# A change to a kernel

A Trainium2 kernel in raw Bass for eight cores. Each change is traced through the code before it is run; then its result is given, and at the end why.

## The inputs

From the reference program:

~~~python
kernel_name = 'mk_prb_d2_jaxref_r8_879a21'
~~~

The reference program's inputs, by name, type and shape, before any split over the cores:

~~~text
L0_attn_inputs: float32 [4, 512, 512]
L0_attn_conv_w: float32 [3, 512, 384]
L0_attn_conv_b: float32 [384]
L0_attn_wq: float32 [128, 16, 64]
L0_attn_bq: float32 [16, 64]
L0_attn_wk: float32 [128, 16, 64]
L0_attn_bk: float32 [16, 64]
L0_attn_wv: float32 [128, 16, 64]
L0_attn_bv: float32 [16, 64]
L0_attn_wo: float32 [16, 64, 128]
L0_attn_bo: float32 [128]
L0_attn_proj_w: float32 [128, 512]
L0_attn_proj_b: float32 [512]
L0_ffn_W_base: float32 [512, 512]
L0_ffn_b_base: float32 [512]
L0_ffn_W_router: float32 [8, 512]
L0_ffn_A_stack: float32 [8, 16, 512]
L0_ffn_B_stack: float32 [8, 512, 16]
L1_attn_wq: float32 [512, 512]
L1_attn_bq: float32 [512]
L1_attn_wk: float32 [512, 512]
L1_attn_bk: float32 [512]
L1_attn_wv: float32 [512, 512]
L1_attn_bv: float32 [512]
L1_attn_wl: float32 [512, 512]
L1_attn_bl: float32 [512]
L1_ffn_qweight_gu: uint32 [64, 2752]
L1_ffn_qzeros_gu: uint32 [4, 344]
L1_ffn_scales_gu: float32 [4, 2752]
L1_ffn_g_idx_gu: int32 [512]
L1_ffn_qweight_down: uint32 [172, 512]
L1_ffn_qzeros_down: uint32 [10, 64]
L1_ffn_scales_down: float32 [10, 512]
L1_ffn_g_idx_down: int32 [1376]
~~~

## The kernel

This version passes the check below. Parts that the changes do not touch are left out, as marked.

~~~python
import math
from contextlib import ExitStack
import concourse.bass as bass
from concourse import mybir
F32 = mybir.dt.float32
BF16 = mybir.dt.bfloat16
U32 = mybir.dt.uint32
U16 = mybir.dt.uint16
U8 = mybir.dt.uint8
I32 = mybir.dt.int32
ALU = mybir.AluOpType
ACT = mybir.ActivationFunctionType
AX_X = mybir.AxisListType.X
P = 128
CORES = 8
BATCH, SEQ, D = 4, 512, 512
L = BATCH * SEQ // CORES
HALVES = SEQ // L
NT = L // P
KD = D // P
EPS = 1e-5
TAPS = 3
LC = L + TAPS - 1
NTC = -(-LC // P)
W = 128
H0, DH0 = 16, 64
HG = 4
NHG = H0 // HG
NBLK = L // P
STEPS = NHG * NBLK
NPAIR = H0 * DH0 // P
NE, RANK = 8, 16
ER = NE * RANK
AR = ER + NE
LORA_SCALE = 32.0 / RANK
N_CONV = TAPS * KD * 3 * W
CONV_LOAD = 3 * 3 * W
N_CONV_LOADS = N_CONV // CONV_LOAD
R_WQ = 0
R_WK = R_WQ + H0 * DH0
R_WV = R_WK + H0 * DH0
R_AR = R_WV + H0 * DH0
R_BASE = R_AR + KD * AR
R_WO = R_BASE + KD * D
R_PROJ = R_WO + NPAIR * W
R_B = R_PROJ + D
N_REST = R_B + D
REST_LOADS = [(R_WQ, R_WK), (R_WK, R_WV), (R_WV, R_AR), (R_AR, R_BASE), (R_BASE, R_WO), (R_WO, R_PROJ), (R_PROJ, N_REST)]
H1, DH1 = 32, 16
N_W1 = 3 * KD * D
STAGE = 92 * 1024
KEYS_AT = 32768 + 4096 + 4096 + 16384
QPARTS = (0, 0, 0, 1, 1, 2)
KPARTS = (0, 1, 2, 0, 1, 0)
KS = len(QPARTS) * DH1
HPT = P // DH1
NQ = D // P
NQK = 2 * NQ
TPG = 4
NG = P // TPG
NCH = NT
HB = NG // 2
OB = 4
OA = NG // OB
INTER = 1376
FT = -(-INTER // P)
NPACK = 8
G_GU, G_D = D // P, INTER // P
GU_COLS = 2 * FT * P
GU_ROW = GU_COLS + GU_COLS // NPACK
D_ROW = D + D // NPACK
N_INDEX = KD + FT
C_SHIFT, C_LOW, C_ONES, C_GROUP, N_CONTROL = N_INDEX, N_INDEX + 1, N_INDEX + 2, N_INDEX + 3, N_INDEX + 4
B_CONV, B_Q, B_K, B_V, B_O, B_Q1, B_K1 = 0, 3, 11, 19, 27, 28, 32
N_BF = 36
def spread(ap, n):
    return ap.unsqueeze(2).broadcast_to([ap.shape[0], ap.shape[1], n])
def by_place(ap):
    return ap.rearrange("p (c q g) -> p c q g", q=TPG, g=NG)
def by_token(ap):
    return ap.rearrange("p (c g q) -> p c q g", q=TPG, g=NG)
def carrier_of(nc, ctx, name):
    s = ctx.enter_context(nc.semaphore(name))
    return lambda eng: eng.sem_inc(s, 1)
SIZE = {F32: 4, BF16: 2, U32: 4, I32: 4}
SBUF_FIRST = 16512
class Sbuf:
    def __init__(self, nc):
        self.nc, self.next = nc, SBUF_FIRST
    def __call__(self, name, shape, dt, offset):
        return self.nc.alloc_sbuf_tensor_at(name, shape, dt, offset=offset)
    def bytes_of(self, shape, dt):
        return -(-math.prod(shape[1:]) * SIZE[dt] // 32) * 32
    def small(self, name, shape, dt=F32):
        t = self(name, shape, dt, self.next)
        self.next += self.bytes_of(shape, dt)
        return t
    def room(self, size):
        first = self.next
        self.next += size
        return first
    def row(self, offset, shapes):
        made = []
        for name, shape, dt in shapes:
            made.append(self(name, shape, dt, offset))
            offset += self.bytes_of(shape, dt)
        return made
def layer0(nc, ctx, at, ps, x, w_conv_in, w_rest_in, bias_f, proj_b, base_b, ident, ident_bf, causal, iota8,
           w1_in, gu_packed_in, gu_scales, gu_zeros, index_rows, d_packed_in, d_table, index_in, keep):
    x1, idf, w_conv, xin, w1, gu, idx, w1_loaded, w, dpk, sh, bf = (keep[n] for n in "x1 idf w_conv xin w1 gu idx w1_loaded w_rest dpk sh bf".split())
    def sem(name):
        return ctx.enter_context(nc.semaphore(name))
    sb = at.small
    CHUNKS = [slice(c, min(c + 512, GU_COLS)) for c in range(0, GU_COLS, 512)]
    EARLY_CHUNKS = 2
    CHUNK_AFTER = {2: 2, 4: 3, 6: 4, 7: 5}
    pk, zt = at.row(at.stage + KEYS_AT, (("pk", [P, KD, GU_COLS // 4], U32), ("zt", [P, 2, GU_COLS // 4], U32)))
    xT, conv, kh, prob, probT, qh, vh, a, har, hT, brow = at.row(at.stage, (
        ("xT", [P, KD, LC], F32), ("conv", [P, 3, L], F32), ("kh", [P, NPAIR, 2, L], F32), ("prob", [P, 3, HG * P], F32),
        ("probT", [P, 2, HG * P], F32), ("qh", [P, NPAIR, L], F32), ("vh", [P, NBLK, H0 * DH0], F32), ("a", [P, L], F32),
        ("har", [P, NT, AR], F32), ("hT", [P, L], F32), ("brow", [P, D], F32)))
    o, brow2, neg = at.row(at.stage + KEYS_AT + 6 * GU_COLS, (("o", [P, NPAIR, L], F32), ("brow2", [P, D], F32), ("neg", [P, HG * P], BF16)))
    tab, = at.row(at.stage + 4 * (KD * LC + 3 * L + 2 * NPAIR * L), (("tab", [P, GU_COLS], F32),))
    ir, near, same, wrapped, chosen = at.row(at.stage + 4 * (KD * LC + 3 * L + 2 * NPAIR * L + 3 * HG * P + 2 * HG * P + NPAIR * L), (
        ("ir", [P, P], I32), ("near", [P, P], F32), ("same", [P, P], F32), ("wrapped", [P, P], F32), ("chosen", [P, P], F32)))
    idb = sb("idb", [P, P], BF16)
    io8 = sb("io8", [P, NT * NE])
    gf = sb("gf", [P, N_INDEX])
    gn = sb("gn", [P, N_INDEX])
    mx = sb("mx", [P, 3, HG])
    nmx = sb("nmx", [P, 3, HG])
    sums = sb("sums", [P, 3, HG])
    rsum = sb("rsum", [P, 3, HG])
    stats = sb("stats", [P, NTC, 6])
    mv = sb("mv", [P, NTC, 2])
    veps = sb("veps", [P, NTC])
    rstd = sb("rstd", [P, NTC])
    mhalf = sb("mhalf", [P, NTC])
    rmx = sb("rmx", [P, NT])
    rp = sb("rp", [P, NT, NE])
    rs = sb("rs", [P, NT])
    top = sb("top", [P, NT, 8])
    topi = sb("topi", [P, NT, 8], U32)
    topf = sb("topf", [P, NT, 8])
    wsel = sb("wsel", [P, NT, 2])
    eq = sb("eq", [P, 2, NT, NE])
    comb = sb("comb", [P, NT, NE])
    MM, SC, PT, AV, BASE = 0, 2, 4, 5, 6
    CONV = (MM, MM + 1, BASE)
    XT = SC
    CHOICE = ((XT, XT + 1, XT + 2, XT + 3), (MM, MM + 1, BASE, BASE + 1))
    carry = carrier_of(nc, ctx, "carrier")
    const_in, brow_in, ident_in, index_loaded = (sem(n) for n in "const_in brow_in ident_in index_loaded".split())
    conv_in = [sem(f"conv_in{n}") for n in range(N_CONV_LOADS)]
    rest_in = [sem(f"rest_in{n}") for n in range(len(REST_LOADS))]
    x_in = [sem(f"x_in{t}") for t in range(NTC)]
    res_in, packed_in = sem("res_in"), [sem(f"packed_in{k}") for k in range(KD)]
    gu_in = [sem(f"gu_in{k}") for k in range(KD)]
    rows_in, tab_in, choice_chain, chosen_ready = (sem(n) for n in "rows_in tab_in choice_chain chosen_ready".split())
    chunk_full, chunk_out = sem("chunk_full"), sem("chunk_out")
    zeroed, kh_zeroed, mhalf_set, brow_ready = sem("zeroed"), sem("kh_zeroed"), sem("mhalf_set"), sem("brow_ready")
    index_chain, index_ready, gu_nib, gu_z_turned, gu_z_split, gu_sum = (
        sem(n) for n in "index_chain index_ready gu_nib gu_z_turned gu_z_split gu_sum".split())
    gu_made, base_read = keep["gu_made"], sem("base_read")
    st_done, mv_done, ve_ready, rstd_ready, xn_ready = (sem(n) for n in "st_done mv_done ve_ready rstd_ready xn_ready".split())
    xt_done, xT_act, xT_dve = sem("xt_done"), sem("xT_act"), sem("xT_dve")
    conv_full, conv_ready = sem("conv_full"), sem("conv_ready")
    q_full, k_full, v_full, ar_full = sem("q_full"), sem("k_full"), sem("v_full"), sem("ar_full")
    q_ready, k_even_ready, k_odd_ready, v_ready, har_ready = sem("q_ready"), sem("k_even_ready"), sem("k_odd_ready"), sem("v_ready"), sem("har_ready")
    router_exp, router_chain, comb_ready = sem("router_exp"), sem("router_chain"), sem("comb_ready")
    sc_full, mx_ready, nmx_ready, exp_done = sem("sc_full"), sem("mx_ready"), sem("nmx_ready"), sem("exp_done")
    rsum_ready, prob_ready, tr_full, probT_ready = sem("rsum_ready"), sem("prob_ready"), sem("tr_full"), sem("probT_ready")
    av_done, o_ready, wo_done = sem("av_done"), sem("o_ready"), sem("wo_done")
    hT_full, hT_ready, a_ready = sem("hT_full"), sem("hT_ready"), sem("a_ready")
    res_ready, base_full, x1_ready, st1_done = sem("res_ready"), keep["base_full"], sem("x1_ready"), keep["st1_done"]
    N_CONST = 4
    S_ROUTER = (1, 2, 3, 4, 5, 6)
    R_STEPS = 13
    S_BASE = (5, 7)
    I_STEPS = 4
    S_RESIDUAL = 4
    D_FIRST = 4 * R_AR // (4 * D_ROW)
    D_SECOND = 4 * R_WO // (4 * D_ROW)
    AHEAD = 2
    gi, shift_gu, low, ones = sh[:, 0:N_INDEX], *(sh[:, n:n + 1].bitcast(U32) for n in (C_SHIFT, C_LOW, C_ONES))
    def gu_nibbles(dve, k):
        dve.wait_ge(packed_in[k], 16)
        dve.tensor_scalar(pk[:, k, :], pk[:, k, :], shift_gu, low, ALU.logical_shift_right, ALU.bitwise_and).then_inc(gu_nib, 1)
    def gu_turned(dve, k):
        z = gu[:, k, GU_COLS:GU_ROW].bitcast(U32)
        dve.wait_ge(gu_in[k], 16)
        dve.tensor_scalar(z, z, ones, None, ALU.bitwise_xor).then_inc(gu_z_turned, 1)
    def gu_split(dve, k):
        zv = gu[:, k, GU_COLS:GU_ROW].bitcast(U32).rearrange("p (b n) -> p b n", b=2 * FT)
        halves = zt[:, k % 2, :].rearrange("p (b h n) -> p b h n", b=2 * FT, h=2)
        dve.wait_ge(gu_z_turned, k + 1)
        if k >= 2:
            dve.wait_ge(gu_sum, k - 1)
        dve.tensor_scalar(halves[:, :, 0, :], zv, low, None, ALU.bitwise_and).then_inc(gu_z_split, 1)
        dve.tensor_scalar(halves[:, :, 1, :], zv, 4, low, ALU.logical_shift_right, ALU.bitwise_and).then_inc(gu_z_split, 1)
    def gu_summed(dve, k):
        dve.wait_ge(gu_nib, k + 1)
        dve.wait_ge(gu_z_split, 2 * k + 2)
        v = pk[:, k, :].bitcast(U16)
        dve.tensor_tensor(v, v, zt[:, k % 2, :].bitcast(U16), ALU.add).then_inc(gu_sum, 1)
    def gu_scaled(dve, k, half):
        c = slice(half * GU_COLS // 2, (half + 1) * GU_COLS // 2)
        dve.wait_ge(gu_sum, k + 1)
        dve.wait_ge(chunk_out, KD * (len(CHUNKS) // 2 - 1, len(CHUNKS) - 1)[half] + k + 1)
        v = gu[:, k, c]
        dve.scalar_tensor_tensor(v, pk[:, k, :].bitcast(U8)[:, c], 16.0, v, ALU.subtract, ALU.mult).then_inc(gu_made, 1)
    def mm_bank(use, hg=0):
        n = {"q": 3 * hg + (hg > 0), "k": 3 * hg + 1 + (hg > 0), "v": 3 * hg + 2 + (hg > 0), "ar": 3, "hT": 3 * NHG + 1, "wo": 3 * NHG + 2}[use]
        return MM + n % 2
    def tile_rows(t):
        return min(P, LC - t * P)
    def on_sync(sp):
        def packed(k):
            sp.dma_start(pk[:, k, :], gu_packed_in[:, k * GU_COLS // 4:(k + 1) * GU_COLS // 4]).then_inc(packed_in[k], 16)
        for t in (0, 2):
            sp.dma_start(xin[0:tile_rows(t), t, :], x[t * P:t * P + tile_rows(t), :]).then_inc(x_in[t], 16)
        for k in range(KD // 2, KD):
            sp.dma_start(tab[P // KD * k:P // KD * k + G_GU, :], gu_scales).then_inc(tab_in, 16)
        sp.dma_start(idf[:], ident).then_inc(ident_in, 16)
        sp.dma_start(w_conv[:, 0:CONV_LOAD], w_conv_in[:, 0:CONV_LOAD]).then_inc(conv_in[0], 16)
        for n in range(1, N_CONV_LOADS):
            c = slice(n * CONV_LOAD, (n + 1) * CONV_LOAD)
            sp.dma_start(w_conv[:, c], w_conv_in[:, c]).then_inc(conv_in[n], 16)
            packed(n - 1)
        sp.dma_start(bf[:], bias_f).then_inc(const_in, 16)
        sp.dma_start(idb[:], ident_bf).then_inc(const_in, 16)
        sp.dma_start(neg[:], causal).then_inc(const_in, 16)
        sp.dma_start(io8[:], iota8).then_inc(const_in, 16)
        def rest(n):
            c = slice(*REST_LOADS[n])
            sp.dma_start(w[:, c], w_rest_in[:, c]).then_inc(rest_in[n], 16)
        rest(0)
        rest(1)
        packed(KD - 1)
        for n in range(2, len(REST_LOADS)):
            rest(n)
        sp.wait_ge(conv_full, 3)
        for n in range(3):
            c = slice(n * KD * D, (n + 1) * KD * D)
            sp.dma_start(w1[:, c], w1_in[:, c]).then_inc(w1_loaded[n], 16)
        sp.dma_start(x1[:], x[1:1 + L, :].rearrange("(t p) d -> p t d", p=P)).then_inc(res_in, 16)
        sp.dma_start(brow[:], bass.AP(proj_b.tensor, 0, [[0, P], [1, D]])).then_inc(brow_in, 16)
        sp.dma_start(brow2[:], bass.AP(base_b.tensor, 0, [[0, P], [1, D]])).then_inc(brow_in, 16)
        sp.dma_start(dpk[:].rearrange("p n c -> p (n c)"), d_packed_in).then_inc(keep["dpk_in"], 16)
    def on_pool(pool):
        def choose():
            def step(n, ins):
                ins.then_inc(choice_chain, 1)
                pool.wait_ge(choice_chain, n)
            group = sh[:, C_GROUP:C_GROUP + 1].bitcast(F32)
            pool.wait_ge(rows_in, 16)
            step(1, pool.tensor_copy(near[:], ir[:]))
            step(2, pool.tensor_scalar(near[:], near[:], float(-G_GU), float(G_GU - 1), ALU.max, ALU.min))
            pool.wait_ge(index_loaded, 16)
            pool.tensor_scalar(same[:], near[:], group, None, ALU.is_equal)
            step(3, pool.tensor_scalar(wrapped[:], near[:], float(G_GU), group, ALU.add, ALU.is_equal))
            pool.tensor_tensor(chosen[:], same[:], wrapped[:], ALU.add).then_inc(chosen_ready, 1)
        def gather(k):
            pool.indirect_dma_start(gu[:, k, GU_COLS:GU_ROW], None, gu_zeros, bass.IndirectOffsetOnAxis(idx[:, k:k + 1], 0)).then_inc(gu_in[k], 16)
        pool.memset(mv[:], 0.0).then_inc(zeroed, 1)
        pool.memset(mhalf[:], -0.5).then_inc(mhalf_set, 1)
        pool.wait_ge(mhalf_set, 1)
        choose()
        for n, c in enumerate((slice(0, 1), slice(1, NTC))):
            pool.wait_ge(ve_ready, n + 1)
            pool.tensor_tensor(rstd[:, c], veps[:, c], mhalf[:, c], ALU.pow).then_inc(rstd_ready, 1)
        pool.wait_ge(index_ready, 1)
        for k in range(KD):
            gather(k)
        pool.wait_ge(xn_ready, NTC)
        for half in range(2):
            pool.memset(kh[half * DH0:(half + 1) * DH0, :, 1 - half, :], 0.0).then_inc(kh_zeroed, 1)
            pool.wait_ge(kh_zeroed, half + 1)
        for s in range(STEPS):
            pool.wait_ge(rsum_ready, s + 1)
            pv = prob[:, s % 3, :].rearrange("p (h k) -> p h k", h=HG)
            pool.tensor_tensor(pv, pv, spread(rsum[:, s % 3, :], P), ALU.mult).then_inc(prob_ready, 1)
            if s == S_RESIDUAL:
                pool.wait_ge(brow_in, 32)
                pool.tensor_tensor(brow[:], brow[:], brow2[:], ALU.add).then_inc(brow_ready, 1)
                pool.wait_ge(brow_ready, 1)
                pool.wait_ge(res_in, 16)
            if S_RESIDUAL <= s < S_RESIDUAL + NT:
                t = s - S_RESIDUAL
                pool.tensor_tensor(x1[:, t, :], x1[:, t, :], brow[:], ALU.add).then_inc(res_ready, 1)
        pool.wait_ge(v_full, NHG)
        for n in range(D_FIRST):
            pool.indirect_dma_start(keep["d"][:, n, :], None, d_table, bass.IndirectOffsetOnAxis(idx[:, KD + n:KD + n + 1], 0)).then_inc(keep["d_in"], 16)
        pool.wait_ge(base_read, 1)
        for n in range(D_FIRST, D_SECOND):
            pool.indirect_dma_start(keep["d"][:, n, :], None, d_table, bass.IndirectOffsetOnAxis(idx[:, KD + n:KD + n + 1], 0)).then_inc(keep["d_in"], 16)
    def on_act(act):
        def spread_out(n):
            c = CHUNKS[n]
            for k in range(KD):
                act.wait_ge(chunk_full, KD * n + k + 1)
                act.activation(gu[:, k, c], ps[:, CHOICE[n % 2 if n < EARLY_CHUNKS else 0][k], 0:c.stop - c.start], ACT.Copy).then_inc(chunk_out, 1)
        def bias(col, r=slice(0, P)):
            return bf[r, col:col + 1]
        def queries(hg):
            act.wait_ge(q_full, hg + 1)
            for hp in range(2):
                act.activation(qh[:, 2 * hg + hp, :], ps[:, mm_bank("q", hg), hp * L:(hp + 1) * L], ACT.Identity,
                               bias=bias(B_Q + 2 * hg + hp)).then_inc(q_ready, 1)
        def even_keys(hg):
            act.wait_ge(k_full, hg + 1)
            r = slice(0, DH0)
            for hp in range(2):
                act.activation(kh[r, 2 * hg + hp, 0, :], ps[r, mm_bank("k", hg), hp * L:(hp + 1) * L], ACT.Identity,
                               bias=bias(B_K + 2 * hg + hp, r)).then_inc(k_even_ready, 1)
        def exps(s):
            act.wait_ge(nmx_ready, s + 1)
            if s >= 3:
                act.wait_ge(tr_full, s - 2)
            for h in range(HG):
                e = act.activation(prob[:, s % 3, h * P:(h + 1) * P], ps[:, SC + s % 2, h * P:(h + 1) * P], ACT.Exp,
                                   bias=nmx[:, s % 3, h:h + 1], scale=DH0 ** -0.5, accum_out=sums[:, s % 3, h:h + 1])
            e.then_inc(exp_done, 1)
        def outputs(hg):
            act.wait_ge(av_done, NBLK * (hg + 1))
            for hp in range(2):
                act.activation(o[:, 2 * hg + hp, :], ps[:, AV, hp * L:(hp + 1) * L], ACT.Identity,
                               bias=bias(B_V + 2 * hg + hp)).then_inc(o_ready, 1)
        act.dma_start(xin[0:tile_rows(1), 1, :], x[P:P + tile_rows(1), :]).then_inc(x_in[1], 16)
        act.dma_start(ir[:], index_rows).then_inc(rows_in, 16)
        act.dma_start(sh[:], index_in).then_inc(index_loaded, 16)
        for k in range(KD // 2):
            act.dma_start(tab[P // KD * k:P // KD * k + G_GU, :], gu_scales).then_inc(tab_in, 16)
        for n in range(EARLY_CHUNKS):
            spread_out(n)
        for k in range(0, KD, 2):
            act.wait_ge(xt_done, k + 1)
            act.activation(xT[:, k, :], ps[:, XT + k, 0:LC], ACT.Copy).then_inc(xT_act, 1)
        for n in range(EARLY_CHUNKS, len(CHUNKS)):
            spread_out(n)
        act.wait_ge(const_in, 16 * N_CONST)
        for m in range(3):
            act.wait_ge(conv_full, m + 1)
            act.activation(conv[:, m, :], ps[:, CONV[m], 0:L], ACT.Identity, bias=bias(B_CONV + m)).then_inc(conv_ready, 1)
        act.wait_ge(kh_zeroed, 2)
        queries(0)
        even_keys(0)
        act.wait_ge(ar_full, 1)
        act.activation(har[:], ps[:, mm_bank("ar"), 0:NT * AR].rearrange("p (t n) -> p t n", t=NT), ACT.Copy).then_inc(har_ready, 1)
        queries(1)
        even_keys(1)
        for s in range(STEPS + 3):
            if s < STEPS:
                exps(s)
            if s % NBLK == 0 and s // NBLK + AHEAD < NHG:
                queries(s // NBLK + AHEAD)
                even_keys(s // NBLK + AHEAD)
            if s % NBLK == 0 and s >= 4:
                outputs((s - 4) // NBLK)
            if s == S_ROUTER[0] + 1:
                act.wait_ge(router_chain, 2)
                act.activation(rp[:], rp[:], ACT.Exp).then_inc(router_exp, 1)
            if s == STEPS:
                act.wait_ge(hT_full, 1)
                act.activation(hT[:], ps[:, mm_bank("hT"), 0:L], ACT.Copy).then_inc(hT_ready, 1)
        act.wait_ge(wo_done, 1)
        act.activation(a[:], ps[:, mm_bank("wo"), 0:L], ACT.Identity, bias=bias(B_O)).then_inc(a_ready, 1)
    def on_dve(dve):
        def norm():
            def stats_of(t):
                dve.wait_ge(x_in[t], 16)
                dve.bn_stats(stats[0:tile_rows(t), t, :], xin[0:tile_rows(t), t, :]).then_inc(st_done, 1)
            def moments_of(t):
                dve.wait_ge(st_done, t + 1)
                carry(dve)
                dve.bn_aggr(mv[0:tile_rows(t), t, :], stats[0:tile_rows(t), t, :]).then_inc(mv_done, 1)
            def guarded(first, end, n):
                dve.wait_ge(mv_done, end)
                dve.tensor_scalar(veps[:, first:end], mv[:, first:end, 1], EPS, None, ALU.add).then_inc(ve_ready, 1)
            dve.wait_ge(zeroed, 1)
            stats_of(0)
# ... lines 382 to 393 left out
            def step(n, ins):
                ins.then_inc(index_chain, 1)
                dve.wait_ge(index_chain, n)
# ... lines 397 to 407 left out
        def odd_keys(hg):
            dve.wait_ge(k_full, hg + 1)
            r = slice(DH0, P)
            for hp in range(2):
                dve.tensor_scalar(kh[r, 2 * hg + hp, 1, :], ps[r, mm_bank("k", hg), hp * L:(hp + 1) * L],
                                  bf[r, B_K + 2 * hg + hp:B_K + 2 * hg + hp + 1], None, ALU.add).then_inc(k_odd_ready, 1)
        def values(hg):
            dve.wait_ge(v_full, hg + 1)
            n = HG * DH0
            dve.tensor_copy(vh[:, :, hg * n:(hg + 1) * n], ps[:, mm_bank("v", hg), :].rearrange("p (b n) -> p b n", b=NBLK)).then_inc(v_ready, 1)
        def chain(n, ins):
            ins.then_inc(router_chain, 1)
            dve.wait_ge(router_chain, n)
        def router_shift():
            dve.wait_ge(har_ready, 1)
            chain(1, dve.tensor_reduce(rmx[:], har[:, :, ER:AR], AX_X, ALU.max))
            chain(2, dve.tensor_tensor(rp[:], har[:, :, ER:AR], spread(rmx[:], NE), ALU.subtract))
        def router_probs():
            dve.wait_ge(router_exp, 1)
            chain(3, dve.tensor_reduce(rs[:], rp[:], AX_X, ALU.add))
            chain(4, dve.reciprocal(rs[:], rs[:]))
            chain(5, dve.tensor_tensor(rp[:], rp[:], spread(rs[:], NE), ALU.mult))
        def router_top():
            carry(dve)
            for t in range(NT):
                top_i = dve.max(top[:, t, :], rp[:, t, :])
            chain(6, top_i)
            carry(dve)
            for t in range(NT):
                idx_i = dve.max_index(topi[:, t, :], top[:, t, :], rp[:, t, :])
            chain(7, idx_i)
        def router_share():
            dve.tensor_tensor(rs[:], top[:, :, 0], top[:, :, 1], ALU.add)
            chain(8, dve.tensor_copy(topf[:], topi[:]))
            chain(9, dve.reciprocal(rs[:], rs[:]))
            chain(10, dve.tensor_tensor(wsel[:], top[:, :, 0:2], spread(rs[:], 2), ALU.mult))
# ... lines 444 to 452 left out
        def router_weigh():
            for t in range(NT):
                hv = har[:, t, 0:ER].rearrange("p (e r) -> p e r", e=NE)
                dve.scalar_tensor_tensor(hv, hv, LORA_SCALE, spread(comb[:, t, :], RANK), ALU.mult, ALU.mult).then_inc(comb_ready, 1)
        ROUTER = (router_shift, router_probs, router_top, router_share, router_combine, router_weigh)
        def maxes(s):
            dve.wait_ge(sc_full, s + 1)
            dve.tensor_reduce(mx[:, s % 3, :], ps[:, SC + s % 2, :].rearrange("p (h k) -> p h k", h=HG), AX_X, ALU.max).then_inc(mx_ready, 1)
            dve.wait_ge(mx_ready, s + 1)
            if s >= 3:
                dve.wait_ge(exp_done, s - 2)
            dve.tensor_scalar(nmx[:, s % 3, :], mx[:, s % 3, :], -DH0 ** -0.5, None, ALU.mult).then_inc(nmx_ready, 1)
        def recips(s):
            dve.wait_ge(exp_done, s + 1)
            if s >= 3:
                dve.wait_ge(prob_ready, s - 2)
            dve.reciprocal(rsum[:, s % 3, :], sums[:, s % 3, :]).then_inc(rsum_ready, 1)
        def probT_copy(s):
            dve.wait_ge(tr_full, s + 1)
            if s >= 2:
                dve.wait_ge(av_done, s - 1)
            dve.tensor_copy(probT[:, s % 2, :], ps[:, PT, :]).then_inc(probT_ready, 1)
        norm()
        indices()
        for k in range(1, KD, 2):
            dve.wait_ge(xt_done, k + 1)
            dve.tensor_copy(xT[:, k, :], ps[:, XT + k, 0:LC]).then_inc(xT_dve, 1)
        def prepared(k):
            gu_nibbles(dve, k)
            gu_turned(dve, k)
            gu_split(dve, k)
            gu_summed(dve, k)
# ... lines 485 to 522 left out
    def on_pe(pe):
        def transposes_in():
            for t in range(NTC):
                pe.wait_ge(xn_ready, t + 1)
                for k in range(KD):
                    r = tile_rows(t)
                    last = pe.transpose(ps[:, XT + k, t * P:t * P + r], xin[0:r, t, k * P:(k + 1) * P], idf[0:r, 0:r])
                    if t == NTC - 1:
                        last.then_inc(xt_done, 1)
        def scales_chosen(n):
            c = CHUNKS[n]
            if n == EARLY_CHUNKS:
                pe.wait_ge(xT_act, KD // 2)
                pe.wait_ge(xT_dve, KD // 2)
            for k in range(KD):
                if n > EARLY_CHUNKS:
                    pe.wait_ge(chunk_out, KD * (n - 1) + k + 1)
                r = slice(P // KD * k, P // KD * k + G_GU)
                pe.matmul(ps[:, CHOICE[n % 2 if n < EARLY_CHUNKS else 0][k], 0:c.stop - c.start], chosen[r, :], tab[r, c], start=True, stop=True).then_inc(chunk_full, 1)
        def convolution():
            for j in range(TAPS):
                for k in range(KD):
# ... lines 545 to 553 left out
                    for m in range(3):
                        last = pe.matmul(ps[:, CONV[m], 0:L], w_conv[:, c + m * W:c + (m + 1) * W], xT[:, k, j:j + L], start=first, stop=end)
                        if end:
                            last.then_inc(conv_full, 1)
                    if j * KD + k in CHUNK_AFTER:
                        scales_chosen(CHUNK_AFTER[j * KD + k])
        def project_q(hg):
            if hg == 0:
                pe.wait_ge(conv_ready, 1)
                pe.wait_ge(rest_in[0], 16)
            elif hg == 1:
                pe.wait_ge(v_ready, 1)
            else:
                pe.wait_ge(k_even_ready, 2 * hg)
                pe.wait_ge(k_odd_ready, 2 * hg)
            for hp in range(2):
                c = R_WQ + (2 * hg + hp) * P
                last = pe.matmul(ps[:, mm_bank("q", hg), hp * L:(hp + 1) * L], w[:, c:c + P], conv[:, 0, :], start=True, stop=True)
            last.then_inc(q_full, 1)
        def project_k(hg):
            if hg == 0:
                pe.wait_ge(conv_ready, 2)
                pe.wait_ge(rest_in[1], 16)
            elif hg == 1:
                pe.wait_ge(har_ready, 1)
            else:
                pe.wait_ge(v_ready, hg)
            for hp in range(2):
                c = R_WK + (2 * hg + hp) * P
                last = pe.matmul(ps[:, mm_bank("k", hg), hp * L:(hp + 1) * L], w[:, c:c + P], conv[:, 1, :], start=True, stop=True)
            last.then_inc(k_full, 1)
        def project_v(hg):
            pe.wait_ge(q_ready, 2 * hg + 2)
            if hg == 0:
                pe.wait_ge(conv_ready, 3)
                pe.wait_ge(rest_in[2], 16)
            n = HG * DH0
            for b in range(NBLK):
                last = pe.matmul(ps[:, mm_bank("v", hg), b * n:(b + 1) * n], conv[:, 2, b * P:(b + 1) * P],
                                 w[:, R_WV + hg * n:R_WV + (hg + 1) * n], start=True, stop=True)
            last.then_inc(v_full, 1)
        def tokens(t):
            return slice(1 + t * P, 1 + (t + 1) * P)
        def project_ar():
            pe.wait_ge(k_even_ready, 2)
            pe.wait_ge(k_odd_ready, 2)
            pe.wait_ge(rest_in[3], 16)
            for t in range(NT):
                for k in range(KD):
                    last = pe.matmul(ps[:, mm_bank("ar"), t * AR:(t + 1) * AR], xT[:, k, tokens(t)], w[:, R_AR + k * AR:R_AR + (k + 1) * AR],
                                     start=(k == 0), stop=(k == KD - 1))
            last.then_inc(ar_full, 1)
        def base(t):
            pe.wait_ge(rest_in[4], 16)
            for k in range(KD):
                last = pe.matmul(ps[:, BASE + t, :], xT[:, k, tokens(t)], w[:, R_BASE + k * D:R_BASE + (k + 1) * D], start=(k == 0), stop=False, skip_group_check=True)
            if t == NT - 1:
                last.then_inc(base_read, 1)
        def scores(s):
            hg, b = s // NBLK, s % NBLK
            if b == 0:
                pe.wait_ge(q_ready, 2 * hg + 2)
                pe.wait_ge(k_even_ready, 2 * hg + 2)
                pe.wait_ge(k_odd_ready, 2 * hg + 2)
            if s >= 2:
                pe.wait_ge(exp_done, s - 1)
            bank = ps[:, SC + s % 2, :]
            pe.matmul(bank, idb[:], neg[:], start=True, stop=False, skip_group_check=True)
            for hp in range(2):
                last = pe.matmul(bank[:, hp * 2 * P:(hp + 1) * 2 * P], qh[:, 2 * hg + hp, b * P:(b + 1) * P],
                                 kh[:, 2 * hg + hp, :, b * P:(b + 1) * P], start=False, stop=(hp == 1), skip_group_check=True)
            last.then_inc(sc_full, 1)
        def transposes(s):
            pe.wait_ge(prob_ready, s + 1)
            if s >= 1:
                pe.wait_ge(probT_ready, s)
            for h in range(HG):
                last = pe.transpose(ps[:, PT, h * P:(h + 1) * P], prob[:, s % 3, h * P:(h + 1) * P], idf[:])
            last.then_inc(tr_full, 1)
        def weighted(s):
            hg, b = s // NBLK, s % NBLK
            pe.wait_ge(probT_ready, s + 1)
            if b == 0:
                pe.wait_ge(v_ready, hg + 1)
                if hg > 0:
                    pe.wait_ge(o_ready, 2 * hg)
            for h in range(HG):
                r, c = DH0 * (h % 2), h // 2 * L + b * P
                last = pe.matmul(ps[r:r + DH0, AV, c:c + P], vh[:, b, (hg * HG + h) * DH0:(hg * HG + h + 1) * DH0],
                                 probT[:, s % 2, h * P:(h + 1) * P], start=True, stop=True, skip_group_check=True)
            last.then_inc(av_done, 1)
        def out_proj(hg):
            pe.wait_ge(o_ready, 2 * hg + 2)
            if hg == 0:
                pe.wait_ge(v_ready, NHG)
                pe.wait_ge(rest_in[5], 16)
            for hp in range(2):
                n = 2 * hg + hp
                last = pe.matmul(ps[:, mm_bank("wo"), 0:L], w[:, R_WO + n * W:R_WO + (n + 1) * W], o[:, n, :], start=(n == 0), stop=(n == NPAIR - 1), skip_group_check=True)
            if hg == NHG - 1:
                last.then_inc(wo_done, 1)
        def adapters_turned():
            pe.wait_ge(comb_ready, NT)
            pe.wait_ge(k_even_ready, 2 * NHG)
            pe.wait_ge(k_odd_ready, 2 * NHG)
            for t in range(NT):
                last = pe.transpose(ps[:, mm_bank("hT"), t * P:(t + 1) * P], har[:, t, 0:ER], idf[:])
            last.then_inc(hT_full, 1)
        pe.wait_ge(tab_in, 16 * KD)
        pe.wait_ge(chosen_ready, 1)
        for n in range(EARLY_CHUNKS):
            scales_chosen(n)
        pe.wait_ge(ident_in, 16)
        pe.wait_ge(chunk_out, KD)
        transposes_in()
        convolution()
        project_q(0)
        project_k(0)
        project_v(0)
        project_ar()
        project_q(1)
        project_k(1)
        project_v(1)
        pe.wait_ge(const_in, 16 * N_CONST)
        for s in range(STEPS + 3):
            if s < STEPS:
                scores(s)
            if s % NBLK == 0 and s // NBLK + AHEAD < NHG:
                project_q(s // NBLK + AHEAD)
                project_k(s // NBLK + AHEAD)
            if s % NBLK == 1 and s // NBLK + AHEAD < NHG:
                project_v(s // NBLK + AHEAD)
            if s in S_BASE:
                base(S_BASE.index(s))
            if s == STEPS:
                adapters_turned()
                out_proj(0)
                out_proj(1)
            if s == STEPS + 1:
                out_proj(2)
            if 2 <= s < STEPS + 2:
                transposes(s - 2)
            if 3 <= s:
                weighted(s - 3)
        pe.wait_ge(hT_ready, 1)
        pe.wait_ge(rest_in[6], 16)
        for t in range(NT):
            pe.matmul(ps[:, BASE + t, :], hT[:, t * P:(t + 1) * P], w[:, R_B:R_B + D], start=False, stop=False, skip_group_check=True)
        out_proj(NHG - 1)
        pe.wait_ge(a_ready, 1)
        for t in range(NT):
            pe.matmul(ps[:, BASE + t, :], a[:, t * P:(t + 1) * P], w[:, R_PROJ:R_PROJ + D], start=False, stop=True, skip_group_check=True).then_inc(base_full, 1)
    return on_sync, on_pool, on_act, on_dve, on_pe
def layer1(nc, ctx, at, ps, bias_f, bv1, d_table, qk_dram, out, keep):
    x1, idf, w1, gu, d, idx, mv, w1_loaded, dpk, sh, bf = (keep[n] for n in "x1 idf w1 gu d idx mv1 w1_loaded dpk sh bf".split())
    def sem(name):
        return ctx.enter_context(nc.semaphore(name))
    sb = at.small
    NH = 4
    third = 4 * KD * D
    yf, vT = at.row(at.w1, (("yf", [P, NCH, D], F32), ("vT", [P, NCH, D], F32)))
    S, = at.row(at.w1 + third, (("S", [P, NCH, NG, H1], F32),))
    th, gs, h = at.row(at.w1 + 2 * third, (("th", [P, 2, L], F32), ("gs", [P, 2, L], F32), ("h", [P, NH, L], F32)))
    vb, xT, xn, qb, kb, vp3, qk3 = at.row(at.stage, (
        ("vb", [P, NCH, NG, 2, TPG, 2, DH1], BF16), ("xT1", [P, KD, L], F32), ("xn1", [P, NT, D], F32),
        ("qb", [KS, H1, L], BF16), ("kb", [KS, H1, L], BF16), ("vp3", [P, NCH, NG, 3, DH1], BF16), ("qk3", [P, NQK, 3, L], BF16)))
    pp, osb = at.row(at.stage + KEYS_AT - 16384, (("pp", [P, NCH, 3, NG * H1], BF16), ("osb", [P, OA, OB, H1], F32)))
    T, cx, ct = at.row(at.stage + KEYS_AT + 16384 + 6144, (
        ("T", [P, NCH, NG * H1], F32), ("cx", [P, OA * TPG, DH1], F32), ("ct", [P, NCH // 2, DH1, H1], F32)))
    dzt = at("dzt", [P, FT, D // 4], U32, at.rest + 4 * FT * D_ROW)
    rf = at("rf", [P, 2, L], F32, at.rest + 4 * FT * D_ROW)
    bvb = at("bvb", [P, D], F32, at.stage + STAGE - 4 * D)
    mx, sm, rs = at.row(at.stage + 32768 + 4096, (("mx1", [P, NCH, NG], F32), ("sm1", [P, NCH, NG], F32), ("rs1", [P, NCH, NG], F32)))
    veps = keep["veps1"]
    rstd = sb("rstd1", [P, NT])
    mhalf = sb("mhalf1", [P, NT])
    MM, ACC, SC, OUT = 0, 2, 4, 6
    TR, XT = SC, SC
    carry = carrier_of(nc, ctx, "carrier1")
    const_in, qk_in, out_out = sem("const1_in"), sem("qk_in"), sem("out_out")
    qk_out = [sem("q_out"), sem("k_out")]
    d_in = keep["d_in"]
    names = ("mhalf_set1 zeroed1 rstd_ready1 xn_ready1 xt_done1 xT_act1 xT_dve1 "
             "qk_full v_full1 hi_ready r_ready mid_ready lo_ready y_ready sc_full1 mx_ready1 sub_ready exp_ready "
             "vT_ready vh_ready vr_ready vm_ready vl_ready v_hm_placed v_l_placed sum_ready rs_ready p_ready T_ready ph_ready T_rest pm_ready pl_ready "
             "av_done1 o_ready1 otr_full cx_ready ct_ready x1c_ready gu_full th_done gs_done h_ready down_done y_done "
             "d_nib d_z_turned d_z_split d_sum d_made")
    s_ = {n: sem(n) for n in names.split()}
    def v_view(c):
        return vT[:, c, :].rearrange("p (d g) -> p g d", g=NG)
    def gu_tile(m, k, up):
        c = (2 * m + up) * P
        return gu[:, k, c:c + P]
    shift, low, ones = (sh[:, n:n + 1].bitcast(U32) for n in (C_SHIFT, C_LOW, C_ONES))
    M_SCORES, M_WEIGHTED, M_TURNED = (3, 4), (7, 8), (8, 9)
    LAG = 3
    D_SECOND = 4 * R_WO // (4 * D_ROW)
    def on_sync(sp):
        sp.dma_start(bvb[:], bass.AP(bv1.tensor, 0, [[0, P], [1, D]])).then_inc(const_in, 16)
        for u in range(NQK):
            sp.wait_ge(s_["lo_ready"], u + 1)
            sp.dma_start(qk_dram[u // NQ, u % NQ].rearrange("w p t -> p w t"), qk3[:, u, :, :]).then_inc(qk_out[u // NQ], 16)
            if u % NQ == NQ - 1:
                n, dst, parts = ((0, qb, QPARTS), (1, kb, KPARTS))[u // NQ]
                sp.wait_ge(qk_out[n], 16 * NQ)
                for place, part in enumerate(parts):
                    src = bass.AP(qk_dram.tensor, (n * NQ * 3 + part) * P * L, [[HPT * L, DH1], [3 * P * L, NQ], [1, HPT * L]])
                    own = dst[place:KS:len(parts), :, :].rearrange("p (u h) t -> p u (h t)", h=HPT)
                    sp.dma_start(own, src).then_inc(qk_in, 16)
        for t in range(NT):
            sp.wait_ge(s_["y_done"], t + 1)
            sp.dma_start(out[t * P:(t + 1) * P, :], x1[:, t, :]).then_inc(out_out, 16)
        sp.wait_ge(out_out, 16 * NT)
    def on_pool(pool):
        def gather(n):
            pool.indirect_dma_start(d[:, n, :], None, d_table, bass.IndirectOffsetOnAxis(idx[:, KD + n:KD + n + 1], 0)).then_inc(d_in, 16)
        def last_qk(u):
            pool.wait_ge(s_["mid_ready"], u + 1)
            pool.tensor_tensor(qk3[:, u, 2, :], rf[:, u % 2, :], qk3[:, u, 1, :], ALU.subtract).then_inc(s_["lo_ready"], 1)
        def v_rest(c):
            pool.wait_ge(s_["vh_ready"], c + 1)
            pool.tensor_tensor(v_view(c), v_view(c), vp3[:, c, :, 0, :], ALU.subtract).then_inc(s_["vr_ready"], 1)
        def v_last(c):
            pool.wait_ge(s_["vm_ready"], c + 1)
            pool.tensor_tensor(vp3[:, c, :, 2, :], v_view(c), vp3[:, c, :, 1, :], ALU.subtract).then_inc(s_["vl_ready"], 1)
        def normalise(c):
            pool.wait_ge(s_["rs_ready"], c + 1)
            pool.tensor_tensor(S[:, c, :, :], S[:, c, :, :], spread(rs[:, c, :], H1), ALU.mult).then_inc(s_["p_ready"], 1)
        def last_part(c):
            pool.wait_ge(s_["pm_ready"], c + 1)
            pool.tensor_tensor(pp[:, c, 2, :], T[:, c, :], pp[:, c, 1, :], ALU.subtract).then_inc(s_["pl_ready"], 1)
        def context(c):
            pool.wait_ge(s_["ct_ready"], c + 1)
            v = x1[:, c, :].rearrange("p (h d) -> p h d", d=DH1)
            pool.tensor_tensor(v, v, ct[:, 0, :, :].rearrange("p d h -> p h d"), ALU.add).then_inc(s_["x1c_ready"], 1)
# ... lines 789 to 803 left out
        after = {3: (normalise, 0), 4: (normalise, 1), 5: (last_part, 0), 6: (last_part, 1), 9: (context, 0), 10: (context, 1)}
        for f, c in ((normalise, 0), (normalise, 1), (last_part, 0), (last_part, 1), (context, 0), (context, 1)):
            f(c)
    def on_act(act):
        def qk_parts(u):
            act.wait_ge(s_["qk_full"], u + 1)
            act.activation(qk3[:, u, 0, :], ps[:, MM + u % 2, 0:L], ACT.Identity, bias=bf[:, B_Q1 + u:B_Q1 + u + 1]).then_inc(s_["hi_ready"], 1)
            act.wait_ge(s_["r_ready"], u + 1)
            act.activation(qk3[:, u, 1, :], rf[:, u % 2, :], ACT.Copy).then_inc(s_["mid_ready"], 1)
        def v_first(c):
            act.wait_ge(s_["vT_ready"], c + 1)
            act.activation(vp3[:, c, :, 0, :], v_view(c), ACT.Copy).then_inc(s_["vh_ready"], 1)
        def v_mid(c):
            act.wait_ge(s_["vr_ready"], c + 1)
            act.activation(vp3[:, c, :, 1, :], v_view(c), ACT.Copy).then_inc(s_["vm_ready"], 1)
        def place_l(c):
            act.wait_ge(s_["vl_ready"], c + 1)
            act.wait_ge(s_["zeroed1"], NQK)
            for q in range(TPG):
                r = slice(32 * q, 32 * q + 32)
                last = act.activation(vb[r, c, :, 1, q, 0, :], vp3[r, c, :, 2, :], ACT.Copy)
            last.then_inc(s_["v_l_placed"], 1)
        def exps(c):
            act.wait_ge(s_["sub_ready"], 2 * c + 2)
            v = S[:, c, :, :].rearrange("p g t -> p (g t)")
            act.activation(v, v, ACT.Exp, scale=DH1 ** -0.5).then_inc(s_["exp_ready"], 1)
        def prob_hi(c):
            act.wait_ge(s_["T_ready"], c + 1)
            act.wait_ge(s_["sc_full1"], NCH)
            act.activation(pp[:, c, 0, :], T[:, c, :], ACT.Copy).then_inc(s_["ph_ready"], 1)
        def prob_mid(c):
            act.wait_ge(s_["T_rest"], c + 1)
            act.activation(pp[:, c, 1, :], T[:, c, :], ACT.Copy).then_inc(s_["pm_ready"], 1)
        def o_copy(c):
            act.wait_ge(s_["av_done1"], c + 1)
            if c > 0:
                act.wait_ge(s_["otr_full"], c)
            for hf in range(2):
                act.activation(osb[:, :, 2 * hf:2 * hf + 2, :].rearrange("p a b h -> p b a h"),
                               ps[:, OUT + hf, :].rearrange("p (b a h) -> p b a h", b=2, h=H1), ACT.Copy).then_inc(s_["o_ready1"], 1)
        def gate_tanh(m):
            act.wait_ge(s_["gu_full"], m + 1)
            if m >= 2:
                act.wait_ge(s_["gs_done"], m - 1)
            act.activation(th[:, m % 2, :], ps[:, MM + m % 2, 0:L], ACT.Tanh, scale=0.5).then_inc(s_["th_done"], 1)
        for k in range(0, KD, 2):
            act.wait_ge(s_["xt_done1"], k + 1)
            act.activation(by_place(xT[:, k, :]), by_token(ps[:, XT + k, 0:L]), ACT.Copy).then_inc(s_["xT_act1"], 1)
        for u in range(NQK):
            qk_parts(u)
# ... lines 854 to 858 left out
        at = {1: ((place_l, 0),), 2: ((place_l, 1),), 3: ((exps, 0),), 4: ((exps, 1),), 5: ((prob_hi, 0), (prob_mid, 0)), 6: ((prob_hi, 1), (prob_mid, 1)), 7: ((o_copy, 0),), 8: ((o_copy, 1),)}
# ... lines 860 to 864 left out
    def on_dve(dve):
        def norm():
            for t in range(NT):
                dve.wait_ge(s_["rstd_ready1"], t + 1)
                dve.tensor_scalar(xn[:, t, :].rearrange("p (b r) -> p b r", b=NPACK), x1[:, t, :].rearrange("p (r b) -> p b r", b=NPACK),
                                  mv[:, t, 0:1], rstd[:, t:t + 1], ALU.subtract, ALU.mult).then_inc(s_["xn_ready1"], 1)
        def rest(u):
            dve.wait_ge(s_["hi_ready"], u + 1)
            if u >= 2:
                dve.wait_ge(s_["lo_ready"], u - 1)
            dve.scalar_tensor_tensor(rf[:, u % 2, :], ps[:, MM + u % 2, 0:L], bf[:, B_Q1 + u:B_Q1 + u + 1], qk3[:, u, 0, :], ALU.add, ALU.subtract).then_inc(s_["r_ready"], 1)
        def value_rows(c):
            dve.wait_ge(const_in, 16)
            dve.wait_ge(s_["v_full1"], c + 1)
            dve.tensor_tensor(yf[:, c, :], ps[:, MM + c % 2, :], bvb[:], ALU.add).then_inc(s_["y_ready"], 1)
            dve.wait_ge(s_["y_ready"], c + 1)
            dve.transpose(vT[:, c, :], yf[:, c, :]).then_inc(s_["vT_ready"], 1)
        def place_hm(c):
            dve.wait_ge(s_["vm_ready"], c + 1)
            dve.wait_ge(s_["zeroed1"], NQK)
            for q in range(TPG):
                r = slice(32 * q, 32 * q + 32)
                last = dve.tensor_copy(vb[r, c, :, 0, q, :, :], vp3[r, c, :, 0:2, :])
            last.then_inc(s_["v_hm_placed"], 1)
# ... lines 889 to 899 left out
        def sums(c):
            dve.wait_ge(s_["exp_ready"], c + 1)
            dve.tensor_reduce(sm[:, c, :], S[:, c, :, :], AX_X, ALU.add).then_inc(s_["sum_ready"], 1)
            dve.wait_ge(s_["sum_ready"], c + 1)
            dve.reciprocal(rs[:, c, :], sm[:, c, :]).then_inc(s_["rs_ready"], 1)
        def turn(c):
            dve.wait_ge(s_["p_ready"], c + 1)
            dve.transpose(T[:, c, :], S[:, c, :, :].rearrange("p g t -> p (g t)")).then_inc(s_["T_ready"], 1)
        def prob_rest(c):
            dve.wait_ge(s_["ph_ready"], c + 1)
            dve.tensor_tensor(T[:, c, :], T[:, c, :], pp[:, c, 0, :], ALU.subtract).then_inc(s_["T_rest"], 1)
# ... lines 911 to 921 left out
        def d_nibbles():
            dve.wait_ge(keep["dpk_in"], 16)
            v = dpk[:].rearrange("p n c -> p (n c)")
            dve.tensor_scalar(v, v, shift, low, ALU.logical_shift_right, ALU.bitwise_and).then_inc(s_["d_nib"], 1)
        def d_prepared():
            dve.wait_ge(d_in, 16 * FT)
            z, half = d[:, :, D:D_ROW].bitcast(U32), D // NPACK
            dve.tensor_scalar(z, z, ones, None, ALU.bitwise_xor).then_inc(s_["d_z_turned"], 1)
            dve.wait_ge(s_["d_z_turned"], 1)
            dve.wait_ge(s_["lo_ready"], NQK)
            dve.tensor_scalar(dzt[:, :, 0:half], z, low, None, ALU.bitwise_and).then_inc(s_["d_z_split"], 1)
        def d_summed():
            z, half = d[:, :, D:D_ROW].bitcast(U32), D // NPACK
            dve.tensor_scalar(dzt[:, :, half:2 * half], z, 4, low, ALU.logical_shift_right, ALU.bitwise_and).then_inc(s_["d_z_split"], 1)
            dve.wait_ge(s_["d_nib"], 1)
            dve.wait_ge(s_["d_z_split"], 2)
            v = dpk[:].rearrange("p n c -> p (n c)").bitcast(U16)
            dve.tensor_tensor(v, v, dzt[:].rearrange("p n c -> p (n c)").bitcast(U16), ALU.add).then_inc(s_["d_sum"], 1)
        def d_scaled(n):
            dve.wait_ge(s_["d_sum"], 1)
            v = d[:, n, 0:D]
            dve.scalar_tensor_tensor(v, dpk[:, n, :].bitcast(U8), 16.0, v, ALU.subtract, ALU.mult).then_inc(s_["d_made"], 1)
# ... lines 944 to 952 left out
        for k in range(1, KD, 2):
            dve.wait_ge(s_["xt_done1"], k + 1)
            dve.tensor_copy(by_place(xT[:, k, :]), by_token(ps[:, XT + k, 0:L])).then_inc(s_["xT_dve1"], 1)
        d_nibbles()
        for u in range(NQK):
# ... lines 958 to 963 left out
        before = {1: ((place_hm, 0), (d_scaled, 0)), 2: ((place_hm, 1), (d_scaled, 1), (d_scaled, 2)), 3: ((max_sub, 0),), 4: ((sums, 0), (max_sub, 1)), 5: ((turn, 0), (sums, 1), (prob_rest, 0)), 6: ((turn, 1), (prob_rest, 1))}
        after = {8: ((fold, 0),), 9: ((fold, 1),)}
# ... lines 966 to 979 left out
    def on_pe(pe):
        def transposes_in():
            pe.wait_ge(s_["xn_ready1"], NT)
            for k in range(KD):
                for t in range(NT):
                    last = pe.transpose(ps[:, XT + k, t * P:(t + 1) * P], xn[:, t, k * P:(k + 1) * P], idf[:])
                last.then_inc(s_["xt_done1"], 1)
        def project_qk(u):
# ... lines 988 to 991 left out
            for k in range(KD):
# ... lines 993 to 995 left out
                c = (u // NQ * KD + k) * D + u % NQ * P
                last = pe.matmul(ps[:, MM + u % 2, 0:L], w1[:, c:c + P], xT[:, k, :], start=(k == 0), stop=(k == KD - 1))
            last.then_inc(s_["qk_full"], 1)
        def project_v(c):
            pe.wait_ge(w1_loaded[2], 16)
            pe.wait_ge(s_["r_ready"], NQK - 1 + c)
            for k in range(KD):
                n = (2 * KD + k) * D
                last = pe.matmul(ps[:, MM + c % 2, :], xT[:, k, c * P:(c + 1) * P], w1[:, n:n + D], start=(k == 0), stop=(k == KD - 1))
            last.then_inc(s_["v_full1"], 1)
        def scores(c):
# ... lines 1007 to 1009 left out
            for g in range(NG):
                for q in range(TPG):
                    t = c * P + NG * q + g
                    col = (g % HB) * H1
                    last = pe.matmul(ps[32 * q:32 * q + 32, SC + g // HB, col:col + H1], qb[:, :, t], kb[:, :, t],
                                     start=True, stop=True, skip_group_check=True)
            last.then_inc(s_["sc_full1"], 1)
        def weighted(c):
# ... lines 1018 to 1022 left out
            for g in range(NG):
# ... lines 1024 to 1026 left out
                for n in range(3):
                    pe.matmul(out_g, v_hm, p3[n], start=(n == 0), stop=False, skip_group_check=True)
                last = pe.matmul(out_g, v_l0, p3[0], start=False, stop=True, skip_group_check=True)
            last.then_inc(s_["av_done1"], 1)
        def transposes_out(c):
# ... lines 1032 to 1039 left out
        def gate_up(m):
# ... lines 1041 to 1046 left out
            for up in range(2):
                for k in range(KD):
                    last = pe.matmul(ps[:, MM + m % 2, up * L:(up + 1) * L], gu_tile(m, k, up), xT[:, k, :], start=(k == 0), stop=(k == KD - 1))
            last.then_inc(s_["gu_full"], 1)
        def down(n):
            pe.wait_ge(s_["h_ready"], n + 1)
            pe.wait_ge(s_["d_made"], n + 1)
            for t in range(NT):
                last = pe.matmul(ps[:, ACC + t, :], h[:, n % NH, t * P:(t + 1) * P], d[:, n, 0:D], start=(n == 0), stop=(n == FT - 1), skip_group_check=True)
                if t == NT - 1 or n == FT - 1:
                    last.then_inc(s_["down_done"], 1)
# ... lines 1058 to 1075 left out
def block_kernel(nc, x, w_conv_in, w_rest_in, bias_f, proj_b, base_b, w1_in, bv1, gu_packed_in, gu_scales, gu_zeros, index_rows, d_packed_in, d_table, index_in,
                 ident, ident_bf, causal, iota8, out):
    qk_dram = nc.dram_tensor("qk_dram", [2, NQ, 3, P, L], BF16, kind="Internal").ap()
    with ExitStack() as ctx:
        at = Sbuf(nc)
# ... lines 1081 to 1083 left out
        at.w1 = at.room(4 * N_W1)
        keep["w_conv"], keep["xin"] = at.row(at.w1, (("w_conv", [P, N_CONV], F32), ("xin", [P, NTC, D], F32)))
        keep["w1"] = at("w1", [P, N_W1], F32, at.w1)
        at.rest = at.room(max(4 * N_REST, 4 * FT * (D_ROW + D // 4)))
        keep["w_rest"], keep["d"] = at("w_rest", [P, N_REST], F32, at.rest), at("d", [P, FT, D_ROW], F32, at.rest)
        at.stage = at.room(STAGE)
        keep["d_in"] = ctx.enter_context(nc.semaphore("d_in"))
        keep["w1_loaded"] = [ctx.enter_context(nc.semaphore(f"w1_loaded{n}")) for n in range(3)]
        for n in ("gu_made", "dpk_in", "base_full", "st1_done", "ve1_ready"):
            keep[n] = ctx.enter_context(nc.semaphore(n))
        ps = ctx.enter_context(nc.psum_tensor("ps", [P, 8, 512], F32))
# ... lines 1095 to 1099 left out
            def _(sp):
                first_layer[0](sp)
                second_layer[0](sp)
            @block.gpsimd
            def _(pool):
                first_layer[1](pool)
                second_layer[1](pool)
            @block.scalar
            def _(act):
                first_layer[2](act)
                second_layer[2](act)
            @block.vector
            def _(dve):
                first_layer[3](dve)
                second_layer[3](dve)
            @block.tensor
            def _(pe):
                first_layer[4](pe)
                second_layer[4](pe)
def tiles(a):
    import numpy as np
    return np.ascontiguousarray(a.reshape(-1, P, a.shape[1]).transpose(1, 0, 2).reshape(P, -1))
def column_order():
    import numpy as np
    f = row_order()
    return np.stack([np.where(f < INTER, up * INTER + f, 2 * INTER).reshape(FT, P) for up in range(2)], 1).reshape(-1)
def row_order():
    import numpy as np
    return np.concatenate([m * P + 2 * np.arange(P // 2) + half for m in range(FT) for half in range(2)])
def byte_planes(a):
    import numpy as np
    return np.ascontiguousarray(a).view(np.uint8).reshape(*a.shape, 4)
def words(a):
    import numpy as np
    return np.ascontiguousarray(a).view(np.uint32)
def kernel(**inputs):
# ... lines 1136 to 1168 left out
    shared = {
# ... lines 1170 to 1174 left out
        "causal": np.tile(above, (1, HG)), "iota8": np.tile(np.arange(NE, dtype=np.float32), (P, NT)),
# ... lines 1176 to 1180 left out
    args = {k: nc.dram_tensor(k, v.shape, mybir.dt.from_np(v.dtype), kind="ExternalInput").ap() for k, v in cores[0].items()}
    out = nc.dram_tensor("out", [L, D], F32, kind="ExternalOutput").ap()
# ... lines 1183 to 1186 left out
~~~

## The check

Each version is built for the chip and then run in the instruction-level simulator with its race detector on. The run must end, and the outputs must be finite and agree with the reference within bounds. A version can fail by a data race, a semaphore race, a deadlock, NaN or inf, wrong values, a read of memory that it has not written, or a refusal by the build. The simulator fills memory that was never written with NaN and refuses most reads of bytes that still belong to an earlier tile. The race detector takes semaphore waits and drains, with what follows from them, as order. Queue order serves between TensorE's matmuls and transposes, except in the row-tile case below; on another engine it does not order a compute instruction's write after an earlier compute instruction's read, whatever the distance. It also counts as data races, when nothing orders them, two engines on one PSUM bank and 32-partition quadrant, reads included; two matmuls from different row tiles of one tiling mode into one bank and quadrant; and two Pool instructions in which different Q7 cores both read or both write the same 16 partitions, the cores being counted from each operand's start partition. A wait on an engine's compute instruction covers its earlier compute instructions. Most reads of SBUF or PSUM bytes last written under another tensor's name are refused, padding included.

## Change 1, to the kernel above

~~~diff
--- before.py
+++ after.py
@@ -115,10 +115,10 @@
     EARLY_CHUNKS = 2
     CHUNK_AFTER = {2: 2, 4: 3, 6: 4, 7: 5}
     pk, zt = at.row(at.stage + KEYS_AT, (("pk", [P, KD, GU_COLS // 4], U32), ("zt", [P, 2, GU_COLS // 4], U32)))
-    xT, conv, kh, prob, probT, qh, vh, a, har, hT, brow = at.row(at.stage, (
+    xT, conv, kh, prob, probT, qh, vh, a, har, hT, brow, blank = at.row(at.stage, (
         ("xT", [P, KD, LC], F32), ("conv", [P, 3, L], F32), ("kh", [P, NPAIR, 2, L], F32), ("prob", [P, 3, HG * P], F32),
         ("probT", [P, 2, HG * P], F32), ("qh", [P, NPAIR, L], F32), ("vh", [P, NBLK, H0 * DH0], F32), ("a", [P, L], F32),
-        ("har", [P, NT, AR], F32), ("hT", [P, L], F32), ("brow", [P, D], F32)))
+        ("har", [P, NT, AR], F32), ("hT", [P, L], F32), ("brow", [P, D], F32), ("blank", [P, 512], BF16)))
     o, brow2, neg = at.row(at.stage + KEYS_AT + 6 * GU_COLS, (("o", [P, NPAIR, L], F32), ("brow2", [P, D], F32), ("neg", [P, HG * P], BF16)))
     tab, = at.row(at.stage + 4 * (KD * LC + 3 * L + 2 * NPAIR * L), (("tab", [P, GU_COLS], F32),))
     ir, near, same, wrapped, chosen = at.row(at.stage + 4 * (KD * LC + 3 * L + 2 * NPAIR * L + 3 * HG * P + 2 * HG * P + NPAIR * L), (
@@ -156,6 +156,7 @@
     x_in = [sem(f"x_in{t}") for t in range(NTC)]
     res_in, packed_in = sem("res_in"), [sem(f"packed_in{k}") for k in range(KD)]
     gu_in = [sem(f"gu_in{k}") for k in range(KD)]
+    blank_set = sem("blank_set")
     rows_in, tab_in, choice_chain, chosen_ready = (sem(n) for n in "rows_in tab_in choice_chain chosen_ready".split())
     chunk_full, chunk_out = sem("chunk_full"), sem("chunk_out")
     zeroed, kh_zeroed, mhalf_set, brow_ready = sem("zeroed"), sem("kh_zeroed"), sem("mhalf_set"), sem("brow_ready")
@@ -265,6 +266,7 @@
         pool.memset(mv[:], 0.0).then_inc(zeroed, 1)
         pool.memset(mhalf[:], -0.5).then_inc(mhalf_set, 1)
         pool.wait_ge(mhalf_set, 1)
+        pool.memset(blank[:], 0.0).then_inc(blank_set, 1)
         choose()
         for n, c in enumerate((slice(0, 1), slice(1, NTC))):
             pool.wait_ge(ve_ready, n + 1)
@@ -659,10 +661,19 @@
             for t in range(NT):
                 last = pe.transpose(ps[:, mm_bank("hT"), t * P:(t + 1) * P], har[:, t, 0:ER], idf[:])
             last.then_inc(hT_full, 1)
+        def keep_busy(count):
+            for _ in range(count):
+                pe.matmul(ps[:, CHOICE[1][0], :], blank[:, 0:P], blank[:], start=True, stop=True, skip_group_check=True)
+        pe.wait_ge(blank_set, 1)
+        keep_busy(10)
         pe.wait_ge(tab_in, 16 * KD)
         pe.wait_ge(chosen_ready, 1)
         for n in range(EARLY_CHUNKS):
             scales_chosen(n)
+        pe.wait_ge(ve_ready, 1)
+        keep_busy(4)
+        pe.wait_ge(ve_ready, 2)
+        keep_busy(4)
         pe.wait_ge(ident_in, 16)
         pe.wait_ge(chunk_out, KD)
         transposes_in()
~~~

### Trace

1. The diff, in order.
 - `blank`, [P, 512] BF16, joins the end of the `at.row(at.stage, ...)` row.
 - Semaphore `blank_set` is created.
 - Pool: `memset(blank)`, incrementing `blank_set`, between the wait on `mhalf_set` and `choose()`.
 - PE: `keep_busy(count)` writes `ps[:, CHOICE[1][0], :]` from `blank`. Ten calls run after a wait on `blank_set`, four after `ve_ready >= 1`, and four after `ve_ready >= 2`. The last two groups sit between the early `scales_chosen` calls and `transposes_in()`.

2. Does `blank` lie on other live bytes? Offsets from `at.stage`, with L = 256, LC = 258, AR = 136:
 - xT 4128, conv 3072 (7200), kh 16384 (23584), prob 6144 (29728), probT 4096 (33824), qh 8192 (42016);
 - vh 8192 (50208), a 1024 (51232), har 1088 (52320), hT 1024 (53344), brow 2048 (55392).
 So `blank` covers 55392 to 56416. `pk` starts at KEYS_AT = 57344. `tab` covers 23584 to 34848, and the `ir` group 42016 to 44576. No layer 0 name shown shares the bytes. In layer 1, `qb` covers 40960 to 57344, but it is loaded by DMA after the q projections come back, long after these matmuls on the PE queue. The stage room is fixed, so no space total moves.

3. Is the operand written and legal? The memset writes all 128 partitions and 1024 bytes, and `pe.wait_ge(blank_set, 1)` precedes the first read. Both matmul operands are bf16, stationary [128, 128] and moving [128, 512]; the output is 512 fp32 columns, exactly one bank. Pool writes SBUF only. The neighbouring Pool memsets touch other bytes, the next Pool read is of `ir`, and all of these operands start at partition 0, so the eight cores share nothing new here.

4. Can the new waits hang? `blank_set` rises once on Pool, behind only a wait on its own memset. `ve_ready` is raised by DVE in `guarded`, shown as following `mv_done`, which follows `st_done` and `x_in`. No printed step of that chain waits on PE. Part of `norm` is left out, so its call order is not seen. The waits are threshold waits on one engine's increments, and Pool already waits on the same values 1 and 2. No semaphore race is visible.

5. Which bank? `MM, SC, PT, AV, BASE = 0, 2, 4, 5, 6`, and `CHOICE = ((XT, ...), (MM, MM + 1, BASE, BASE + 1))` with XT = 2. So `CHOICE[0]` is banks 2, 3, 4, 5 and `CHOICE[1]` is banks 0, 1, 6, 7. `CHOICE[1][0]` is bank 0, all four quadrants.

6. First group of ten: PE writes bank 0 before any `scales_chosen`. No other engine has a printed access to bank 0 that early; ACT's first PSUM read waits for `chunk_full >= 1`. The later write of bank 0 by PE, with `start=True`, comes behind on the TensorE queue, where PSUM writes land in issue order. That later matmul uses rows 0 to 3, while the filler uses the full array, so they are not two row tiles of one tiling mode. This group closes.

7. The early chunks. `scales_chosen(0)` writes banks 2 to 5 and takes `chunk_full` to 4. `scales_chosen(1)` runs k = 0 to 3 into banks 0, 1, 6, 7 and takes `chunk_full` to 8. Neither waits on `chunk_out`, because `n == EARLY_CHUNKS` and `n > EARLY_CHUNKS` are both false. On ACT, `spread_out(1)` for k = 0 does `act.wait_ge(chunk_full, 5)`, then reads `ps[:, 0, 0:512]` into `gu[:, 0, 512:1024]`, taking `chunk_out` to 5. The chunk 1 scales thus sit in bank 0 until `chunk_out` reaches 5.

8. Second group of four: what holds it until that read is over? On PE, after `scales_chosen(1)`, come `pe.wait_ge(ve_ready, 1)` and then `keep_busy(4)`. The four matmuls overwrite all 512 columns of bank 0 with zeros. `ve_ready` says that DVE has finished variance plus EPS; its printed chain is DMA, `bn_stats`, `bn_aggr`, `tensor_scalar`, and no printed step of it depends on ACT's `spread_out`. PE's own earlier waits (`blank_set`, `tab_in`, `chosen_ready`) come from Pool and DMAs. ACT issued the `x_in[1]` DMA before `spread_out`, so that link orders nothing after the read.

9. Could the later wait serve? `pe.wait_ge(chunk_out, KD)` stands after both filler groups, and its value 4 covers only chunk 0, in banks 2 to 5. It would not cover the chunk 1 read, which needs 5, even if it came first. Before the change, the writes PE made behind that point went to the XT banks in `transposes_in`. The next shown reuse of bank 0 is the convolution, which reads `xT`; ACT's share of `xT` is produced after both early `spread_out` calls in its FIFO. Its waits are in left-out lines. The filler has no such link.

10. Third group: `ve_ready >= 2` is the same kind of DVE event, so it has the same hole. Depending on time, ACT reads scales, zeros or a mixture. As the Trainium skill's PSUM page states, TensorE writing and ScalarE reading one bank and quadrant at once is a collision, and nothing in the hardware arbitrates it. Zeros in `gu[:, 0, 512:1024]` would also spoil those gate/up weights, but only on schedules where PE arrives first.

11. Weighing. Space, operand legality, initialisation of `blank` and termination close on printed lines. The filler after the early chunks writes bank 0 while ACT's `spread_out(1)`, k = 0, has an unordered read of it. That lack of order holds on every schedule, since only `chunk_out >= 5` or something after it on ACT could supply it. Wrong values are merely possible and come behind it. The forecast is a data race in PSUM bank 0 between PE and ACT.

Verdict before the run: it fails with a data race (chance of passing: 4 in 100).

### Result

The version failed with a data race.

~~~text
PsumBankConflict: PSUM bank conflict (core 0): Activation READ(ps) and the earlier PE WRITE(ps) both use PSUM bank 0, partitions 0-31, and nothing orders them: the earlier instruction is PE instruction #26 and engine Activation is only synchronized with PE instructions through #15.
Prior Instruction I-1101 :  PE Matmult out=[dt.float32@ps_set:[[4096, 128], [1, 512]]] in=[dt.bfloat16@blank_77_set:[[512, 128], [1, 512]], dt.bfloat16@blank_77_set:[[512, 128], [1, 128]]] start_tensor_calc=True stop_tensor_calc=True tile_size=(128, 128) tile_position=(0, 0) 
Current Instruction I-368 : ACT Activation wait:S[chunk_full]>=5 out=[dt.float32@gu_51_set+512:[[12672, 128], [1, 512]]] in=[dt.float32@ps_set:[[4096, 128], [1, 512]], 0, 1, 0] func=ActivationFunctionType.Copy  update:S[chunk_out]++1
~~~

## Trying a fix

Step 8 found it. Activation's read under `chunk_full >= 5` is ordered only after PE #15; PE #26 is the last of the eight bank 0 fillers that `ve_ready` releases. They need `chunk_out >= KD + 1`; another bank would not do, as all eight hold scales then.

~~~diff
--- before.py
+++ after.py
@@ -671,4 +671,5 @@
         for n in range(EARLY_CHUNKS):
             scales_chosen(n)
+        pe.wait_ge(chunk_out, KD + 1)
         pe.wait_ge(ve_ready, 1)
         keep_busy(4)
~~~

Count 5 of `chunk_out` comes from ACT's completed read of bank 0 for chunk 1, so both later filler groups follow it. ACT reaches that count with matmuls already issued on PE, so no cycle arises, and its later increments follow the counted ones. No space changes. The remaining risk is a second fault hidden behind the first, such as the convolution's waits in left-out lines, but queue order covers PE's writes there. Chance of passing: 93 in 100.

The patched version passed the check.

The run confirms that the wait for `chunk_out` 5 orders both later filler groups in the simulator; the patched version was not run on a chip. It cures the fault and keeps all eighteen filler matmuls; the last eight can no longer overlap ACT's first five copies. "Another bank would not do" holds only without a wait: bank 2 under `chunk_out >= 1` would likely serve too, as its scales have been read by then; no run tested that.

## Why change 1 failed

The deciding rule comes from the check's statement: two engines on one PSUM bank and quadrant need an order. A count that says the product is written, as `chunk_full` does, does not say that it has been read.

Before the change, PE's next printed writes behind the early chunks went to the XT banks, whose reads `chunk_out` 4 covers. The next shown reuse of bank 0, the convolution, reads `xT`, of which ACT makes its share after both early `spread_out` calls; the waits that carry this order likely stand in left-out lines.

A chip would be exposed too: the Trainium skill's PSUM page reports a TensorE write against a ScalarE read of one bank and quadrant as a hardware error with wrong data, and zeros landing first would spoil the scales (not run).

The trace in hindsight. The forecast was right, and steps 7 to 9 decided it. The ten and four "calls" of step 1 are matmuls inside three calls of `keep_busy`. The message's `tile_position=(0, 0)` with a 128 by 128 tile fits step 6's full-array filler. Step 10's third group is the same fault, and the one that the message names: with #15 as the fifth early-chunk matmul, #26 is the last matmul of that group. Step 4 rested partly on left-out lines of `norm`. The failing run stopped at the race; the patched version keeps the waits on `blank_set` and both on `ve_ready`, and its pass shows that they end in the simulator. That pass also bears out steps 2 and 3 on the place of `blank` and its memset.

To carry over. When filler matmuls are added on TensorE, look for the last reader of the chosen PSUM bank on every other engine, and check that a wait before the filler covers that reader, through at least the count that it raises or through something ordered after it.
